# A change to a kernel

A Trainium2 kernel in raw Bass. Each change is traced through the code before it is run; then its result is given, and at the end why.

## The inputs

From the reference program:

~~~python
kernel_name = 'mk_seq_preln_d1_jaxref_r4_0d9228'
~~~

The reference program's inputs, by name, type and shape:

~~~text
L0_attn_x: float32 [2, 2048, 256]
L0_attn_Wq: float32 [256, 256]
L0_attn_bq: float32 [256]
L0_attn_Wk: float32 [256, 256]
L0_attn_bk: float32 [256]
L0_attn_Wv: float32 [256, 256]
L0_attn_bv: float32 [256]
L0_attn_Wo: float32 [256, 256]
L0_attn_bo: float32 [256]
L0_attn_nrope_freq: float32 [1]
L0_ffn_gate_w: float32 [8, 256]
L0_ffn_w_up: float32 [8, 768, 256]
L0_ffn_w_down: float32 [8, 256, 384]
L0_ffn_sg_gate: float32 [384, 256]
L0_ffn_sg_up: float32 [384, 256]
L0_ffn_sg_down: float32 [256, 384]
~~~

## The kernel

This version passes the check below. Parts that the changes do not touch are left out, as marked.

~~~python
import concourse.bass as bass
from concourse import mybir
from contextlib import ExitStack
import numpy as np
def add_ffn_kernel(nc, x, wq, bq, wk, bk, wv, bv, wo, bo, freq, gate_t, experts, out):
    F32, F16, I32, U32 = mybir.dt.float32, mybir.dt.float16, mybir.dt.int32, mybir.dt.uint32
    ALU, ACT, AX = mybir.AluOpType, mybir.ActivationFunctionType, mybir.AxisListType
    ds = bass.ds
    P = 128
    N, D = x.shape
    B, H, HD = 2, 4, 64
    T = N // B
    NT, TB = N // P, T // P
    KD = D // P
    QB = 512
    NQ = T // QB
    NK = T // P
    HP = H // 2
    NBLK = B * NQ * HP
    RH = HD // 4
# ... lines 21 to 27 stand in the diff
    UPW = KD * 2 * FF
    DNW = 3 * D
    EARLY = 6
    CH = 2 * FF
    MT = 256
    SHARED_TILES = N // MT
    S1 = 10
    SLOT_TILES = 2 * N // MT + 7
    SDT = (10000.0 - (1.0 - 17 / 100.0) * 10000.0) * 2.0
    MINB = (1.0 - 17 / 100.0) * 10000.0
    ROT = 2.0 * np.pi / (T - 1)
    ctx = ExitStack()
    with ctx:
        def sb(name, shape, dt):
            return ctx.enter_context(nc.sbuf_tensor(name, shape, dt))
        def sem(name):
            return ctx.enter_context(nc.semaphore(name))
        UP16 = EARLY * UPW * 2
        QK16 = H * T
        wide = sb("wide", [P, UP16 + 4 * QK16 + 2 * TB * D], F16)
        UPC, DNC = NE * UPW * 2, NE * DNW * 2
        w_up = wide[:, 0:UPC]
        w_dn = wide[:, UPC:UPC + DNC]
        xrow = wide[:, UPC + DNC:UPC + DNC + NT * ROW].rearrange("p (t n) -> p t n", t=NT)
        xs = xrow[:, :, 2:ROW]
        K1 = wide[:, UP16:UP16 + QK16].rearrange("p (h t) -> p h t", h=H)
        K2 = wide[:, UP16 + QK16:UP16 + 2 * QK16].rearrange("p (h t) -> p h t", h=H)
        Q1 = wide[:, UP16 + 2 * QK16:UP16 + 3 * QK16].rearrange("p (h t) -> p h t", h=H)
        Q2 = wide[:, UP16 + 3 * QK16:UP16 + 4 * QK16].rearrange("p (h t) -> p h t", h=H)
        V = wide[:, UP16 + 4 * QK16:].bitcast(F32).rearrange("p (t d) -> p t d", t=TB)
        xres = sb("xres", [P, NT, D], F32)
# ... lines 59 to 66 left out
        wqkv = sb("wqkv", [P, 2, KD, 3 * D], F16)
# ... lines 68 to 70 left out
        cos = sb("cos", [P, TB, RH], F32)
        sin = sb("sin", [P, TB, RH], F32)
# ... lines 73 to 85 left out
        ang = stage[:, 0, 0:TB * RH].rearrange("p (t j) -> p t j", t=TB)
        empty_ids = stage[:, 1, 0:SLOT_TILES * MT // P].bitcast(U32)
        wst = ring[:, 0:KD * 3 * D].rearrange("p (k n) -> p k n", k=KD)
# ... lines 89 to 98 left out
        zt = sb("zt", [P, ROW], F16)
# ... lines 100 to 106 left out
        wts = sb("wts", [P, 2, NT], F32)
        exid = sb("exid", [P, SLOT_TILES], I32)
        slots = nc.dram_tensor("slots", (SLOT_TILES * MT, ROW), F16, kind="Internal").ap()
        ytok = nc.dram_tensor("ytok", (2 * N + SLOT_TILES * MT, D), F32, kind="Internal").ap()
# ... lines 111 to 119 left out
        qlps = half(6)[0:HD, 512:1024].rearrange("p (h c) -> p h c", h=H)
        kps = half(7)[:, 0:512].rearrange("p (h c) -> p h c", h=H)
        mtps = half(7).rearrange("p (h c) -> p h c", h=2)
        pvps = banks[6]
        def upc(m, part):
            return w_up[:, ds(m * (4 * FF) + part * 2 * FF, 2 * FF)]
        x_in = [sem(f"x_in{b}") for b in range(B)]; f_in = sem("f_in"); w_in = sem("w_in"); b_in = sem("b_in"); k_in = sem("k_in")
        pset = sem("pset"); dset = sem("dset"); aset = sem("aset"); ln_ready = sem("ln_ready")
        dch = sem("dch"); sums_done = sem("sums_done"); mom = sem("mom"); root = sem("root")
        xn_ready = sem("xn_ready"); xhi_ready = sem("xhi_ready"); xlo_ready = sem("xlo_ready")
        xtp_ready = sem("xtp_ready"); xt_ready = sem("xt_ready")
        qkv_ready = sem("qkv_ready"); qk_ready = sem("qk_ready"); v_ready = sem("v_ready")
        ra_ready = sem("ra_ready"); rope_done = sem("rope_done")
        hi_done = sem("hi_done"); qlo_done = sem("qlo_done"); tr_q = sem("tr_q"); tr_k = sem("tr_k")
        q_stored = sem("q_stored"); k_stored = sem("k_stored")
        a_ready = sem("a_ready"); max_done = sem("max_done"); m8_done = sem("m8_done")
        negm = sem("negm"); mT_ready = sem("mT_ready"); mrow = sem("mrow")
        s_ready = sem("s_ready"); exp_done = sem("exp_done"); pv_done = sem("pv_done")
        pacc = sem("pacc"); dacc = sem("dacc"); accp_free = sem("accp_free")
        den_ready = sem("den_ready"); recip_done = sem("recip_done"); pv_copied = sem("pv_copied")
        ot_ready = sem("ot_ready"); wo_ready = sem("wo_ready"); wo_added = sem("wo_added")
        bo_added = sem("bo_added"); st_in = [sem(f"st_in{s}") for s in range(2)]; wh_done = sem("wh_done"); wl_done = sem("wl_done")
        z_out = sem("z_out"); e_out = sem("e_out"); done = sem("done"); g_in = sem("g_in")
        st2 = sem("st2"); rs2 = sem("rs2"); xn2_ready = sem("xn2_ready"); hi2 = sem("hi2"); lo2 = sem("lo2")
        t2_ready = sem("t2_ready"); xf_ready = sem("xf_ready"); lg_ready = sem("lg_ready"); top_v = sem("top_v")
        top_i = sem("top_i"); lg_kept = sem("lg_kept"); rch = sem("rch"); cnt_in = sem("cnt_in"); cnt = sem("cnt"); ew = sem("ew")
        placed = sem("placed"); routed = sem("routed"); w2_in = [sem(f"w2_in{s}") for s in range(4)]; w2h = sem("w2h"); w2l = sem("w2l")
# ... lines 147 to 153 stand in the diff
            return not (isinstance(k, int) and k < 2)
        def schedule(e, b, *stages):
            def tick(k):
                for ahead, stage_ in stages:
                    if 0 <= k + ahead < TB:
# ... lines 159 to 167 left out
        def row_sums(dve, t):
            nc.vector.bn_stats(stats[:, ds(t, 1), :].rearrange("p a n -> p (a n)"),
                               xres[:, ds(t, 1), :].rearrange("p a d -> p (a d)")).then_inc(sums_done, 1)
        def moments(dve, t, c):
            st, mu, va = stats[:, ds(t, TB), :], mean[:, ds(t, TB)], var[:, :]
            dve.wait_ge(sums_done, c * TB + TB)
            nc.vector.tensor_tensor(dm[:, :], st[:, :, 1], st[:, :, 4], ALU.subtract).then_inc(mom, 1)
            nc.vector.tensor_tensor(mu, st[:, :, 1], st[:, :, 4], ALU.add).then_inc(mom, 1)
            nc.vector.tensor_tensor(va, st[:, :, 2], st[:, :, 5], ALU.add).then_inc(mom, 1)
            dve.wait_ge(mom, c * 7 + 3)
            nc.vector.tensor_tensor(dm[:, :], dm[:, :], dm[:, :], ALU.mult).then_inc(mom, 1)
            nc.vector.tensor_scalar(mu, mu, 0.5, None, ALU.mult).then_inc(mom, 1)
            dve.wait_ge(mom, c * 7 + 5)
            nc.vector.scalar_tensor_tensor(out=va, in0=dm[:, :], scalar=D / 4.0, in1=va,
                                           op0=ALU.mult, op1=ALU.add).then_inc(mom, 1)
            dve.wait_ge(mom, c * 7 + 6)
            nc.vector.tensor_scalar(va, va, 1.0 / D, EPS, ALU.mult, ALU.add).then_inc(mom, 1)
        def moments_root(act, c):
            act.wait_ge(mom, c * 7 + 7)
            nc.scalar.activation(var[:, :], var[:, :], ACT.Sqrt).then_inc(root, 1)
        def moments_end(dve, t, c):
            dve.wait_ge(root, c * 3 + 1)
            nc.vector.reciprocal(var[:, :], var[:, :]).then_inc(root, 1)
            dve.wait_ge(root, c * 3 + 2)
            nc.vector.tensor_copy(rstd[:, ds(t, TB)], var[:, :]).then_inc(root, 1)
            dve.wait_ge(root, c * 3 + 3)
# ... lines 194 to 203 left out
                block(n + q * 2 + 1, b, q, 1, (q + 1, 0), False, m)
                block(n + q * 2 + 2, b, q + 1, 0, (q + 1, 1), True, m + 1)
            block(n + 2 * NQ - 1, b, NQ - 1, 1, None, False, None)
            last(n, b)
        block_ = nc.Block()
        block_.__enter__()
        @block_.sync
        def _(sp):
            for c in range(4):
                sp.dma_start(xres[:, 8 * c:8 * c + 8, :],
                             x[c * 1024:(c + 1) * 1024, :].rearrange("(t p) d -> p t d", p=P)).then_inc(x_in[c // 2], 16)
            for i, w in enumerate((wq, wk, wv)):
                sp.dma_start(wst[:, :, i * D:(i + 1) * D], w.rearrange("(k p) n -> p k n", p=P)).then_inc(w_in, 16)
            sp.dma_start(wo_sb[:, :, :], wo.rearrange("(k p) n -> p k n", p=P)).then_inc(k_in, 16)
            sp.dma_start(gate[:, :, :], gate_t.rearrange("(k p) e -> p k e", p=P)).then_inc(g_in, 16)
            sp.wait_ge(pset, 13)
            zrows = slots.rearrange("(c n p) d -> c p n d", p=P, n=13)
            for c in range(SLOT_TILES * MT // P // 13):
                sp.dma_start(zrows[c], zt[:, :].unsqueeze(1).broadcast_to([P, 13, ROW])).then_inc(z_out, 16)
            sp.wait_ge(z_out, 16 * 6)
            sp.dma_start(slots[:, 0:2].rearrange("(c p) n -> p c n", p=P),
                         empty_ids.bitcast(F16).rearrange("p (c n) -> p c n", n=2)).then_inc(e_out, 16)
            for i in range(2):
                if i == 0:
                    sp.wait_ge(dch, 8)
                else:
                    sp.wait_ge(e_out, 16)
                sp.dma_start(stage[:, i, :], experts[:, i * CH:(i + 1) * CH]).then_inc(st_in[i], 16)
            with sp.Fori(0, EARLY - 1) as i:
                for j in range(2):
                    sp.wait_ge(wl_done, i * 2 + j + 1)
                    sp.dma_start(stage[:, j, :], experts[:, ds((i * 2 + j + 2) * CH, CH)]).then_inc(st_in[j], 16)
        @block_.gpsimd
        def _(pool):
# ... lines 238 to 256 left out
            pool.iota(empty_ids, pattern=[[P, SLOT_TILES * MT // P]], base=2 * N, channel_multiplier=1).then_inc(pset, 1)
# ... lines 258 to 261 left out
            pool.iota(iot[:, SLOT_TILES:SLOT_TILES + 16], pattern=[[MT, 16]], base=0, channel_multiplier=0,
# ... lines 263 to 271 left out
            def rope(b, k, s):
                g = b * TB + k
                X = qk[s].rearrange("p (h c j) -> p h c j", h=2 * H, c=4)[:, :, 2:4, :]
                cb = cos[:, ds(k, 1), :].unsqueeze(2).broadcast_to([P, 2 * H, 2, RH])
                sbb = sin[:, ds(k, 1), :].unsqueeze(2).broadcast_to([P, 2 * H, 2, RH])
                pool.wait_ge(qk_ready, g + 1)
                pool.wait_ge(rope_done, (g) * 2 + AHEAD)
                pool.tensor_tensor(ra, X, cb, ALU.mult).then_inc(ra_ready, 1)
                pool.tensor_tensor(rb, X, sbb, ALU.mult).then_inc(ra_ready, 1)
# ... lines 281 to 283 left out
            def prologue(n, b):
                pool.wait_ge(xn_ready, b * TB + TB)
                bo4 = bo_sb[:, :].unsqueeze(1).broadcast_to([P, 4, D])
                for c in range(4):
                    xs = xres[:, ds(b * TB + 4 * c, 4), :]
                    pool.tensor_tensor(xs, xs, bo4, ALU.add).then_inc(bo_added, 1)
            def block(n, b, q, hp, nxt, add, m):
                pool.wait_ge(accp_free, n + 1)
                for j in range(1, 13):
                    pool.wait_ge(exp_done, n * NK + j + 1)
                    if j == 1:
                        pool.tensor_tensor(accp[:, :, :], Pr[:, 0, :, :], Pr[:, 1, :, :], ALU.add).then_inc(pacc, 1)
                    else:
                        pool.wait_ge(pacc, n * 12 + j - 1 + AHEAD)
                        pool.tensor_tensor(accp[:, :, :], accp[:, :, :], Pr[:, j % 4, :, :], ALU.add).then_inc(pacc, 1)
            pool.wait_ge(dch, 10)
            pool.wait_ge(k_in, 16)
            pool.wait_ge(b_in, 64)
            with pool.Fori(0, B) as b:
                schedule(pool, b, (PROJ, rope))
                blocks(pool, b, prologue, block, lambda n, b: None)
        @block_.scalar
        def _(act):
# ... lines 307 to 311 left out
                              v.rearrange("(a n) -> a n", a=1).broadcast_to([P, D])).then_inc(b_in, 16)
            act.dma_start(bo_sb[:, :], bo.rearrange("(a n) -> a n", a=1).broadcast_to([P, D])).then_inc(b_in, 16)
            act.wait_ge(f_in, 16)
            nc.scalar.activation(sm[:, 1:2], sm[:, 0:1], ACT.Exp, scale=-1.0).then_inc(aset, 1)
            act.wait_ge(dch, 3)
            nc.scalar.activation(sm[:, 5:6], sm[:, 4:5], ACT.Ln).then_inc(aset, 1)
            act.wait_ge(dch, 4)
            nc.scalar.activation(jpos[:, 0:RH], jpos[:, 0:RH], ACT.Exp, scale=-1.0 / RH).then_inc(aset, 1)
            act.wait_ge(dch, 7)
            nc.scalar.activation(sin[:, :, :], sin[:, :, :], ACT.Sin).then_inc(aset, 1)
            act.wait_ge(dch, 8)
            nc.scalar.activation(cos[:, :, :], cos[:, :, :], ACT.Sin).then_inc(aset, 1)
            moments_root(act, 0)
            act.wait_ge(w_in, 48)
            nc.scalar.activation(wqkv[:, 0, :, :], wst, ACT.Copy, scale=WS).then_inc(aset, 1)
            def s1(b, k, s):
                g = b * TB + k
                act.wait_ge(xn_ready, g + 1)
                if reused(k):
                    act.wait_ge(xtp_ready, g - 1)
                nc.scalar.activation(xh[s][:, 0, :], xn[s], ACT.Copy).then_inc(xhi_ready, 1)
            def s1b(b, k, s):
                g = b * TB + k
# ... lines 335 to 337 left out
                nc.scalar.activation(xT[s], xtp[s], ACT.Copy).then_inc(xt_ready, 1)
            def s3(b, k, s):
# ... lines 340 to 343 left out
                nc.scalar.activation(qtok[s].rearrange("p h (a c) -> p h a c", a=2),
                                     qv.unsqueeze(2).broadcast_to([P, H, 2, HD]), ACT.Copy).then_inc(hi_done, 1)
                nc.scalar.activation(ktok[s][:, :, 0:HD], kv, ACT.Copy).then_inc(hi_done, 1)
            def s3b(b, k, s):
                g = b * TB + k
                act.wait_ge(tr_q, g + 1)
                nc.scalar.activation(Q1[:, :, ds(k * P, P)], q1ps, ACT.Copy).then_inc(q_stored, 1)
                nc.scalar.activation(Q2[0:HD, :, ds(k * P, P)], qlps, ACT.Copy).then_inc(q_stored, 1)
            def none(*a):
                pass
            def block(n, b, q, hp, nxt, add, m):
                for kt in range(NK):
# ... lines 356 to 364 left out
                    nc.scalar.activation(Pr[:, kt % 4, :, :], spair(kt % 2), ACT.Exp, scale=HD ** -0.5).then_inc(exp_done, 1)
                    if kt == 5 and m is not None:
                        act.wait_ge(st_in[1 - hp], b * ((NQ - 1) * 16) + (q + (hp == 1)) * 16)
                        nc.scalar.activation(upc(m, 0), stage[:, 1 - hp, :], ACT.Copy, scale=XS_).then_inc(wh_done, 1)
                act.wait_ge(pv_done, n + 1)
                act.wait_ge(ot_ready, n + AHEAD)
                nc.scalar.activation(pvraw[:, :], pvps, ACT.Copy).then_inc(pv_copied, 1)
            with act.Fori(0, B) as b:
                schedule(act, b, (SPLIT, s1), (TURNX, s1b), (SPLITQK, s3), (STORE, s3b))
                blocks(act, b, none, block, lambda n, b: moments_root(act, b + 1))
        @block_.vector
        def _(dve):
            chain = [0]
            def link(ins):
                chain[0] += 1
                ins.then_inc(dch, 1)
                dve.wait_ge(dch, chain[0])
            dve.wait_ge(aset, 1)
            link(nc.vector.tensor_scalar(sm[:, 2:3], sm[:, 1:2], 1.0, None, ALU.add))
            link(nc.vector.reciprocal(sm[:, 3:4], sm[:, 2:3]))
            link(nc.vector.tensor_scalar(sm[:, 4:5], sm[:, 3:4], SDT, MINB, ALU.mult, ALU.add))
            dve.wait_ge(aset, 2)
            dve.wait_ge(pset, 4)
            link(nc.vector.tensor_scalar(jpos[:, 0:RH], jpos[:, 0:RH], sm[:, 5:6], None, ALU.mult))
            dve.wait_ge(aset, 3)
            link(nc.vector.tensor_tensor(ang, jpos[:, RH:RH + TB].unsqueeze(2).broadcast_to([P, TB, RH]),
                                         jpos[:, 0:RH].unsqueeze(1).broadcast_to([P, TB, RH]), ALU.mult))
            PI = 3.1415925
            link(nc.vector.tensor_scalar(sin[:, :, :], ang, -ROT, float(np.pi), ALU.mult, ALU.add))
            link(nc.vector.tensor_scalar(sin[:, :, :], sin[:, :, :], PI, -PI, ALU.min, ALU.max))
            link(nc.vector.tensor_scalar(cos[:, :, :], ang, ROT / 2, PI, ALU.mult, ALU.min))
            dve.wait_ge(aset, 5)
            link(nc.vector.tensor_tensor(cos[:, :, :], cos[:, :, :], cos[:, :, :], ALU.mult))
            link(nc.vector.tensor_scalar(cos[:, :, :], cos[:, :, :], -2.0, 1.0, ALU.mult, ALU.add))
            dve.wait_ge(x_in[0], 32)
            for t in range(TB):
                row_sums(dve, t)
            moments(dve, 0, 0)
            moments_end(dve, 0, 0)
            dve.wait_ge(aset, 6)
            nc.vector.scalar_tensor_tensor(out=wqkv[:, 1, :, :].rearrange("p k n -> p (k n)"),
                                           in0=wst.rearrange("p k n -> p (k n)"), scalar=WS,
                                           in1=wqkv[:, 0, :, :].rearrange("p k n -> p (k n)"),
                                           op0=ALU.mult, op1=ALU.subtract).then_inc(ln_ready, 1)
            dve.wait_ge(ln_ready, 1)
            dve.wait_ge(b_in, 64)
            nc.vector.sem_inc(dacc, 3)
            for ahead in (ot_ready, recip_done, k_stored, wo_added):
                dve.sem_inc(ahead, AHEAD)
            def s1(b, k, s):
# ... lines 415 to 417 left out
                nc.vector.tensor_scalar(xn[s], xres[:, ds(g, 1), :].rearrange("p a d -> p (a d)"),
                                        mean[:, ds(g, 1)], rstd[:, ds(g, 1)], ALU.subtract, ALU.mult).then_inc(xn_ready, 1)
# ... lines 420 to 423 left out
            def s2(b, k, s):
# ... lines 425 to 428 left out
                nc.vector.scalar_tensor_tensor(out=qk[s], in0=banks[2 * s], scalar=1.0 / WS, in1=bias[:, 0:2 * D],
                                               op0=ALU.mult, op1=ALU.add).then_inc(qk_ready, 1)
                nc.vector.scalar_tensor_tensor(out=V[:, ds(k, 1), :].rearrange("p a d -> p (a d)"),
                                               in0=banks[2 * s + 1][:, 0:D], scalar=1.0 / WS,
                                               in1=bias[:, 2 * D:3 * D], op0=ALU.mult, op1=ALU.add).then_inc(v_ready, 1)
# ... lines 434 to 448 left out
            def max_col(n):
# ... lines 450 to 452 left out
                nc.vector.tensor_scalar(mt[:, :, HD:HD + 1], m8[:, :].unsqueeze(2), -1.0, None, ALU.mult).then_inc(negm, 1)
# ... lines 454 to 459 left out
            def normed(n, hp):
                dve.wait_ge(recip_done, n * 4 + AHEAD)
                dve.wait_ge(pv_copied, n + AHEAD)
                nc.vector.tensor_tensor(OT[:, hp, :], pvraw[:, :], recip[:, :], ALU.mult).then_inc(ot_ready, 1)
            def add_out(b, q, r):
                dve.wait_ge(wo_ready, (b * NQ + q) * 2 + r + 1)
                xs = xres[:, ds(b * TB + q * 4 + 2 * r, 2), :]
# ... lines 467 to 472 left out
            def block(n, b, q, hp, nxt, add, m):
                for kt in range(NK):
# ... lines 475 to 486 left out
                    if hp and 8 <= kt < 12:
                        if kt == 8:
                            dve.wait_ge(x_in[1], 32)
                            dve.wait_ge(wo_added, b * (2 * NQ) + AHEAD)
                        row_sums(dve, b * -TB + (q * 4 + (TB + kt - 8)))
# ... lines 492 to 495 left out
                    if kt == 12 and m is not None:
                        dve.wait_ge(wh_done, m + 1)
                        nc.vector.scalar_tensor_tensor(out=upc(m, 1), in0=stage[:, 1 - hp, :], scalar=XS_, in1=upc(m, 0),
                                                       op0=ALU.mult, op1=ALU.subtract).then_inc(wl_done, 1)
# ... lines 500 to 521 left out
        def _(pe):
# ... lines 523 to 601 left out
            def block(n, b, q, hp, nxt, add, m):
                for kt in range(NK):
                    rows = rows_of(kt) if nxt else []
# ... lines 605 to 716 left out
        def _(sp):
            def piece(i, j):
                o = i * (2 * CH) + (2 * EARLY + j) * CH if j < 2 else i * (2 * DNW) + source(j - 2)
                sp.dma_start(st_w[j], experts[:, ds(o, CH)]).then_inc(w2_in[j], 16)
            for j in range(4):
                piece(0, j)
            with sp.Fori(0, LATE // 2 - 1) as i:
                for j in range(4):
                    sp.wait_ge(w2l, i * 4 + (j + 1))
                    piece(i + 1, j)
            for j in range(NE - LATE):
                sp.wait_ge(w2l, 2 * LATE - 4 + j + 1)
                sp.dma_start(st_w[j], experts[:, source(LATE + j):source(LATE + j + 1)]).then_inc(w2_in[j], 16)
# ... lines 730 to 737 left out
        def _(act):
            act.sem_inc(xf_ready, 4)
            def high(t, s):
                act.wait_ge(xn2_ready, t + 1)
                nc.scalar.activation(xs[:, ds(t, 1), 0:D], xn2[s].unsqueeze(1), ACT.Copy).then_inc(hi2, 1)
            def columns(t, s):
                act.wait_ge(t2_ready, t + 1)
                act.wait_ge(lg_ready, t + 1)
                nc.scalar.activation(xf[s], banks[s][:, 0:D].rearrange("p (k c) -> p k c", k=KD), ACT.Copy).then_inc(xf_ready, 1)
            def weights(i, j):
                act.wait_ge(w2_in[j], i * 16 + 16)
                if j < 2:
                    nc.scalar.activation(late(i * 2 + j, 0), st_w[j], ACT.Copy, scale=XS_).then_inc(w2h, 1)
                else:
                    nc.scalar.activation(dnc(i * 2 + (j - 2), 0), st_w[j].rearrange("p (k d) -> p k d", k=3), ACT.Copy,
                                         scale=XS_).then_inc(w2h, 1)
            def rest():
                for j in range(NE - LATE):
                    act.wait_ge(w2_in[j], 16 * (LATE // 2 + 1))
                    nc.scalar.activation(dnc(LATE + j, 0), st_w[j].rearrange("p (k d) -> p k d", k=3), ACT.Copy,
                                         scale=XS_).then_inc(w2h, 1)
            flow(act, [(3, high), (2, columns)], weights=weights, middle=lambda: moments_root(act, 3), rest=rest)
# ... lines 760 to 776 left out
        def _(dve):
            def norm(t, s):
# ... lines 779 to 781 left out
                nc.vector.tensor_scalar(xn2[s], xres[:, ds(t, 1), :].rearrange("p a d -> p (a d)"),
                                        mean[:, ds(t, 1)], rstd[:, ds(t, 1)], ALU.subtract, ALU.mult).then_inc(xn2_ready, 1)
            def split(dst_low, dst_high, src, c):
                dve.wait_ge(w2h, c)
                nc.vector.scalar_tensor_tensor(out=dst_low, in0=src, scalar=XS_, in1=dst_high,
                                               op0=ALU.mult, op1=ALU.subtract).then_inc(w2l, 1)
# ... lines 788 to 793 left out
            def middle():
                moments(dve, TB, 3)
                moments_end(dve, TB, 3)
            def rest():
                for j in range(NE - LATE):
# ... lines 799 to 801 left out
            flow(dve, [(4, norm)], early=lambda t: row_sums(dve, t + TB), weights=weights, middle=middle, rest=rest)
# ... lines 803 to 805 left out
        XT = [part(0, s, 512).bitcast(F16).rearrange("p (a c t) -> p a c t", a=2, c=KD) for s in range(2)]
        SG = [part(1024, s, MT) for s in range(2)]
        HF = [part(1536, s, MT) for s in range(2)]
        HH = [part(2048, s, 384).bitcast(F16).rearrange("p (f t) -> p f t", f=3) for s in range(2)]
        HL = [part(2816, s, 384).bitcast(F16).rearrange("p (f t) -> p f t", f=3) for s in range(2)]
# ... lines 811 to 820 stand in the diff
                up(*at(i, j), (lambda: load(*at(i + 1, j + 1))) if more else None,
                   (lambda: (down(*at(i - 1, j - 1)), evac(*at(i - 1, j - 1)))) if before else None)
# ... lines 823 to 839 stand in the diff
        nothing = lambda *a: None
        moe = nc.Block()
        moe.__enter__()
        @moe.sync
        def _(sp):
            for h in range(2):
                sp.wait_ge(scat[h], 16 * 2 * (NT // 2))
            for j in range(2):
                sp.dma_start(xr[j], slots[j * MT:(j + 1) * MT, :].rearrange("(u p) n -> p u n", p=P)).then_inc(xr_in[j], 16)
            def rows_in(i, j):
                sp.wait_ge(ids_kept, i * 2 + (j + 1))
                sp.dma_start(xr[j], slots[ds((i * 2 + j + 2) * MT, MT), :].rearrange("(u p) n -> p u n", p=P)).then_inc(xr_in[j], 16)
# ... lines 852 to 869 stand in the diff
            pool.wait_ge(e_out, 16)
            ids_of = wide[:, UPC + DNC:UPC + DNC + NT * ROW].bitcast(U32).rearrange("p (t n) -> p t n", t=NT)[:, :, 0]
            TH = NT // 2
            for k in range(2):
                for h in range(2):
                    if k:
                        pool.wait_ge(scat[h], 16 * TH)
                    pool.iota(ids_of[:, h * TH:(h + 1) * TH], pattern=[[2 * P, TH]], base=h * TH * 2 * P + k,
                              channel_multiplier=2).then_inc(ids_set, 1)
                    pool.wait_ge(ids_set, 2 * k + h + 1)
# ... lines 880 to 884 left out
            def keep_ids(t, s, loads):
                pool.wait_ge(xtT, t + (S1 + 1))
                pool.wait_ge(xr_in[s], loads)
                if not (isinstance(t, int) and t < 2):
                    pool.wait_ge(ids_moved, t - 1)
                pool.tensor_tensor(kept[:, s, :].unsqueeze(2), xr[s][:, :, 0:2].bitcast(U32),
                                   zt[:, 0:4].bitcast(U32).unsqueeze(2), ALU.add).then_inc(ids_kept, 1)
            def move_ids(t, s, stores):
                pool.wait_ge(ids_kept, t + 1)
                if not (isinstance(t, int) and t < 1):
                    pool.wait_ge(y_read, t + S1)
                if stores is not None:
                    pool.wait_ge(y_out[s], stores)
                pool.tensor_tensor(ids[:, s, :], kept[:, s, :], zt[:, 0:4].bitcast(U32), ALU.add).then_inc(ids_moved, 1)
            def products_out(s):
                for u in range(2):
                    pool.indirect_dma_start(out=ytok, out_offset=bass.IndirectOffsetOnAxis(ap=ids[:, s, u:u + 1], axis=0),
                                            in_=ys[s][:, u, :], in_offset=None).then_inc(y_out[s], 16)
            keep_ids(0, 0, 16), keep_ids(1, 1, 16), move_ids(0, 0, None)
            keep_ids(2, 0, 32), move_ids(1, 1, None), products_out(0)
            with pool.Fori(0, RT // 2 - 1) as i:
# ... lines 906 to 908 left out
            move_ids(RT - 1, 0, 32 * (RT // 2)), products_out(1)
            pool.wait_ge(y_read, S1 + RT)
            pool.wait_ge(ids_moved, RT)
            products_out(0)
        @moe.scalar
        def _(act):
            def make(shared):
                def load(t, s, c):
                    act.wait_ge(xtT, c + 1)
                    nc.scalar.activation(XT[s], half(4 + s).rearrange("p (a c t) -> p a c t", a=2, c=KD), ACT.Copy).then_inc(xte, 1)
                def up(t, s, c, mid, late_):
                    for f in range(3):
                        act.wait_ge(g_ready, c * 3 + f + 1)
                        nc.scalar.activation(SG[fs(s, f)], banks[fs(s, f)][:, 0:MT], ACT.Silu, scale=1.0 / XS_).then_inc(silu, 1)
                        act.wait_ge(h_ready, c * 3 + f + 1)
                        nc.scalar.activation(HH[s][:, f, :], HF[fs(s, f)], ACT.Copy).then_inc(hh_ready, 1)
                        if f == 0 and mid:
                            mid()
                        if f == 1 and late_:
                            late_()
                def evac(t, s, c):
                    if shared:
                        return
                    act.wait_ge(y_ready, c + 1)
                    act.wait_ge(ids_moved, t + 1)
                    nc.scalar.activation(ys[s], banks[6 + s].rearrange("p (u d) -> p u d", u=2), ACT.Copy).then_inc(y_read, 1)
                return load, up, nothing, evac
            act.wait_ge(rch, 1)
            nc.scalar.activation(edif, dif, ACT.Exp).then_inc(ew, 1)
            tiles(act, *make(True), 0, 0, S1)
            tiles(act, *make(False), 0, S1, RT)
            tiles(act, *make(True), S1, S1 + RT, ST - S1)
        @moe.vector
        def _(dve):
            chain = [0]
            def link(ins):
                chain[0] += 1
                ins.then_inc(rch, 1)
                dve.wait_ge(rch, chain[0])
# ... lines 948 to 953 left out
            link(nc.vector.tensor_tensor(dif, v8[:, :, 1], v8[:, :, 0], ALU.subtract))
            dve.wait_ge(top_i, NT)
            link(nc.vector.tensor_copy(i8f, i8[:, :, 0:2]))
            for k in range(2):
                link(nc.vector.tensor_tensor(oh[k], iot[:, 0:8].unsqueeze(1).broadcast_to([P, NT, 8]),
                                             i8f[:, :, k:k + 1].broadcast_to([P, NT, 8]), ALU.is_equal))
            nc.vector.tensor_tensor(m16.rearrange("p (t e) -> p t e", e=8), oh[0], oh[1], ALU.add).then_inc(cnt_in, 1)
            link(nc.vector.memset(one, 1.0))
            dve.wait_ge(cnt, 1)
            link(nc.vector.tensor_copy(tot, banks[7][:, 0:NT * 8].rearrange("p (t e) -> p e t", e=8)))
            for e in range(8):
                link(nc.vector.tensor_tensor_scan(inc[:, e, :], one, tot[:, e, :], 0.0, ALU.mult, ALU.add))
            link(nc.vector.tensor_tensor(cmp, inc[:, :, NT - 1:NT].broadcast_to([P, 8, 16]),
                                         iot[:, SLOT_TILES:SLOT_TILES + 16].unsqueeze(1).broadcast_to([P, 8, 16]), ALU.is_gt))
            link(nc.vector.tensor_reduce(nt, cmp, AX.X, ALU.add))
            link(nc.vector.tensor_tensor_scan(endt, one[:, 0:8], nt, 0.0, ALU.mult, ALU.add))
            link(nc.vector.tensor_tensor(start, endt, nt, ALU.subtract))
            link(nc.vector.tensor_scalar(start, start, float(MT), None, ALU.mult))
            link(nc.vector.tensor_tensor(inc, inc, tot, ALU.subtract))
            link(nc.vector.tensor_tensor(inc, inc, start.unsqueeze(2).broadcast_to([P, 8, NT]), ALU.add))
            link(nc.vector.tensor_tensor(off, banks[6][:, 0:NT * 8].rearrange("p (t e) -> p t e", e=8),
                                         inc.rearrange("p e t -> p t e"), ALU.add))
            for k in range(2):
                link(nc.vector.tensor_tensor(prod[k], oh[k], off, ALU.mult))
                link(nc.vector.tensor_reduce(posf[:, k, :], prod[k], AX.X, ALU.add))
            link(nc.vector.tensor_copy(pos[:, :, :], posf))
            dve.sem_inc(placed, 1)
            link(nc.vector.tensor_tensor(tcmp, iot[:, 0:SLOT_TILES].unsqueeze(2).broadcast_to([P, SLOT_TILES, 7]),
                                         endt[:, 0:7].unsqueeze(1).broadcast_to([P, SLOT_TILES, 7]), ALU.is_ge))
            link(nc.vector.tensor_reduce(exf, tcmp, AX.X, ALU.add))
            link(nc.vector.tensor_copy(exid[:, :], exf))
            dve.wait_ge(ew, 1)
            link(nc.vector.tensor_scalar(dif, edif, 1.0, None, ALU.add))
            link(nc.vector.reciprocal(dif, dif))
# ... lines 988 to 996 stand in the diff
                        dve.wait_ge(hh_ready, c * 3 + f + 1)
                        nc.vector.tensor_tensor(HL[s][:, f, :], HF[fs(s, f)], HH[s][:, f, :], ALU.subtract).then_inc(hl_ready, 1)
                        if f == 1 and late_:
                            late_()
                def evac(t, s, c):
                    if not shared:
                        return
                    dve.wait_ge(y_ready, c + 1)
                    x2 = xres[:, ds(t * 2, 2), :].rearrange("p u d -> p (u d)")
                    nc.vector.scalar_tensor_tensor(out=x2, in0=banks[6 + s], scalar=XS_ ** -2, in1=x2,
                                                   op0=ALU.mult, op1=ALU.add).then_inc(y_read, 1)
# ... lines 1008 to 1029 stand in the diff
            def make(shared):
                def expert(t):
                    return NE - 1 if shared else pe.value_load(exid[0:1, ds(t, 1)], min_val=0, max_val=NE - 2)
                def load(t, s, c):
                    if not shared:
# ... lines 1035 to 1037 left out
                    for a in range(2):
                        for ch in range(KD):
                            for u in range(2):
                                src = xs[:, ds(t * 2 + u, 1), :].rearrange("p a n -> p (a n)") if shared else xr[s][:, u, 2:ROW]
# ... lines 1042 to 1044 left out
                    m.then_inc(xtT, 1)
                def up(t, s, c, mid, late_):
                    pe.wait_ge(xte, c + 1)
                    e = expert(t)
                    for f in range(3):
                        for gu, sm_ in ((0, g_ready), (1, u_ready)):
                            b_ = banks[2 * gu + fs(s, f)][:, 0:MT]
# ... lines 1052 to 1054 left out
                            for wp, xp in ((0, 0), (0, 1), (1, 0)):
                                for ch in range(KD):
                                    o = ch * 4 * FF + wp * 2 * FF + gu * FF + f * P
                                    m = nc.tensor.matmul(b_, w_up[:, ds(e * (2 * UPW) + o, P)], XT[s][:, xp, ch, :],
# ... lines 1059 to 1065 left out
                def down(t, s, c):
                    e = expert(t)
                    pe.wait_ge(hl_ready, c * 3 + 3)
                    if not (isinstance(c, int) and c < 2):
                        pe.wait_ge(y_read, c - 1)
# ... lines 1071 to 1079 left out
                return load, up, down, nothing
# ... lines 1081 to 1083 left out
            tiles(pe, *make(True), 0, 0, S1)
            pe.wait_ge(routed, 1)
            tiles(pe, *make(False), 0, S1, RT)
            tiles(pe, *make(True), S1, S1 + RT, ST - S1)
        moe.__exit__(None, None, None)
_INS = ["x", "wq", "bq", "wk", "bk", "wv", "bv", "wo", "bo", "freq", "gate_t", "experts"]
def kernel(L0_attn_x, L0_attn_Wq, L0_attn_bq, L0_attn_Wk, L0_attn_bk, L0_attn_Wv, L0_attn_bv, L0_attn_Wo, L0_attn_bo,
# ... lines 1091 to 1096 left out
    D, P = x.shape[-1], 128
    sg = _np.concatenate([_np.asarray(L0_ffn_sg_gate), _np.asarray(L0_ffn_sg_up)], 0)[None]
    up = _np.concatenate([_np.asarray(L0_ffn_w_up), sg], 0)
    up = up.transpose(0, 2, 1).reshape(up.shape[0], D // P, P, -1).transpose(2, 0, 1, 3).reshape(P, -1)
    down = _np.concatenate([_np.asarray(L0_ffn_w_down), _np.asarray(L0_ffn_sg_down)[None]], 0)
    down = down.transpose(0, 2, 1).reshape(down.shape[0], -1, P, D).transpose(2, 0, 1, 3).reshape(P, -1)
    given = dict(x=x.reshape(-1, D), wq=L0_attn_Wq, bq=L0_attn_bq, wk=L0_attn_Wk, bk=L0_attn_bk, wv=L0_attn_Wv,
                 bv=L0_attn_bv, wo=L0_attn_Wo, bo=L0_attn_bo, freq=L0_attn_nrope_freq,
                 gate_t=_np.asarray(L0_ffn_gate_w).T, experts=_np.concatenate([up, down], 1))
# ... lines 1106 to 1115 left out
~~~

## The check

Each version is built for the chip and then run in the instruction-level simulator with its race detector on. The run must end, and the outputs must be finite and agree with the reference within bounds. A version can fail by a data race, a semaphore race, a deadlock, NaN or inf, wrong values, a read of memory that it has not written, or a refusal by the build. The simulator fills memory that was never written with NaN and refuses most reads of bytes that still belong to an earlier tile.

## Change 1, to the kernel above

~~~diff
--- before.py
+++ after.py
@@ -21,7 +21,6 @@
     EPS = 1e-5
     AHEAD = 1
     ROW = 2 + 2 * D
-    GS = 4
     WS = 16.0
     XS_ = 32.0
     NE, FF = 9, 384
@@ -147,7 +146,7 @@
         scat = [sem(f"scat{h}") for h in range(2)]; xr_in = [sem(f"xr_in{s}") for s in range(2)]; xtT = sem("xtT"); xte = sem("xte")
         g_ready = sem("g_ready"); u_ready = sem("u_ready"); silu = sem("silu"); h_ready = sem("h_ready")
         hh_ready = sem("hh_ready"); hl_ready = sem("hl_ready"); y_ready = sem("y_ready"); y_read = sem("y_read")
-        y_out = [sem(f"y_out{s}") for s in range(2)]; gat = [sem(f"gat{s}") for s in range(GS)]; ids_set = sem("ids_set"); ids_kept = sem("ids_kept"); ids_moved = sem("ids_moved")
+        y_out = [sem(f"y_out{s}") for s in range(2)]; gat = [sem(f"gat{g}") for g in range(SHARED_TILES)]; ids_set = sem("ids_set"); ids_kept = sem("ids_kept"); ids_moved = sem("ids_moved")
         comb1 = sem("comb1"); comb2 = sem("comb2")
         NORM, SPLIT, TURNX, PROJ, SPLITQK, STORE = 5, 4, 3, 2, 1, 0
         def reused(k):
@@ -811,10 +810,14 @@
         xr = [stage[:, :, :].rearrange("p a n -> p (a n)").bitcast(F16)[:, s * 2 * ROW:(s + 1) * 2 * ROW]
               .rearrange("p (u n) -> p u n", u=2) for s in range(2)]
         ys = [accd[:, s, :].rearrange("p (u d) -> p u d", u=2) for s in range(2)]
-        gbuf = [wide[:, UPC + DNC + s * 8 * D:UPC + DNC + (s + 1) * 8 * D].bitcast(F32)
-                .rearrange("p (t k d) -> p t k d", t=2, k=2) for s in range(GS)]
+        GROW = 8 * D
+        G0 = 4
+        assert G0 * GROW <= 2 * S1 * ROW and (SHARED_TILES - G0) * GROW <= (NE - 1) * 2 * UPW
+        gbuf = [(wide[:, UPC + DNC + g * GROW:UPC + DNC + (g + 1) * GROW] if g < G0
+                 else w_up[:, (g - G0) * GROW:(g - G0 + 1) * GROW])
+                .bitcast(F32).rearrange("p (t k d) -> p t k d", t=2, k=2) for g in range(SHARED_TILES)]
         ST, RT = SHARED_TILES, SLOT_TILES
-        def tiles(e, load, up, down, evac, t0, c0, n, also=None):
+        def tiles(e, load, up, down, evac, t0, c0, n, written_out=False):
             def at(i, j):
                 return t0 + i, (c0 + j) % 2, c0 + i
             def step(i, j, more=True, before=True):
@@ -823,17 +826,13 @@
             load(*at(0, 0))
             step(0, 0, before=False)
             step(1, 1)
-            if also:
-                also(1)
-            pairs = 0 if also else (n - 3) // 2
+            pairs = 0 if written_out else (n - 3) // 2
             if pairs:
                 with e.Fori(0, pairs) as i:
                     for j in range(2):
                         step(i * 2 + (j + 2), j)
             for k in range(2 * pairs + 2, n):
                 step(k, k, more=k < n - 1)
-                if also:
-                    also(k)
             down(*at(n - 1, n - 1)), evac(*at(n - 1, n - 1))
         def fs(s, f):
             return (s + f) % 2
@@ -852,18 +851,16 @@
             with sp.Fori(0, RT // 2 - 1) as i:
                 rows_in(i, 0), rows_in(i, 1)
             rows_in(RT // 2 - 1, 0)
-            sp.wait_ge(xtT, S1 + RT)
+            sp.wait_ge(y_read, S1 + RT)
             for s in range(2):
                 sp.wait_ge(y_out[s], 32 * ((RT + 1 - s) // 2))
-            for c in range(ST + GS):
-                if c >= GS:
-                    g = c - GS
-                    sp.wait_ge(comb2, 2 * g + 2)
-                    sp.dma_start(out[g * MT:(g + 1) * MT, :].rearrange("(t p) d -> p t d", p=P),
-                                 xres[:, 2 * g:2 * g + 2, :]).then_inc(done, 16)
-                if c < ST:
-                    sp.dma_start(gbuf[c % GS], ytok[c * 2 * MT:(c + 1) * 2 * MT, :]
-                                 .rearrange("(t p k) d -> p t k d", p=P, k=2)).then_inc(gat[c % GS], 16)
+            for g in range(ST):
+                sp.dma_start(gbuf[g], ytok[g * 2 * MT:(g + 1) * 2 * MT, :]
+                             .rearrange("(t p k) d -> p t k d", p=P, k=2)).then_inc(gat[g], 16)
+            for g in range(ST):
+                sp.wait_ge(comb2, 2 * g + 2)
+                sp.dma_start(out[g * MT:(g + 1) * MT, :].rearrange("(t p) d -> p t d", p=P),
+                             xres[:, 2 * g:2 * g + 2, :]).then_inc(done, 16)
             sp.wait_ge(done, 16 * ST)
         @moe.gpsimd
         def _(pool):
@@ -988,9 +985,15 @@
             link(nc.vector.tensor_scalar(wts[:, 0, :], dif, XS_ ** -2, None, ALU.mult))
             link(nc.vector.tensor_tensor(wts[:, 1, :], edif, wts[:, 0, :], ALU.mult))
             dve.sem_inc(routed, 1)
-            def make(shared):
+            def beside(k, f):
+                return max(0, 3 * k + f - 4)
+            def make(shared, more=None):
                 def up(t, s, c, mid, late_):
                     for f in range(3):
+                        if more:
+                            k = c - S1 - RT
+                            for g in range(beside(k, f - 1), beside(k, f)):
+                                more(g)
                         dve.wait_ge(silu, c * 3 + f + 1)
                         dve.wait_ge(u_ready, c * 3 + f + 1)
                         nc.vector.tensor_tensor(HF[fs(s, f)], banks[2 + fs(s, f)][:, 0:MT], SG[fs(s, f)], ALU.mult).then_inc(h_ready, 1)
@@ -1008,22 +1011,18 @@
                 return nothing, up, nothing, evac
             def combine(g):
                 dve.wait_ge(y_read, S1 + RT if g < S1 else g + RT + 1)
-                dve.wait_ge(gat[g % GS], 16 * (g // GS + 1))
+                dve.wait_ge(gat[g], 16)
                 for k in range(2):
                     for u in range(2):
                         t = 2 * g + u
                         if k:
                             dve.wait_ge(comb1, t + 1)
-                        nc.vector.scalar_tensor_tensor(out=xres[:, t, :], in0=gbuf[g % GS][:, u, k, :], scalar=wts[:, k, t:t + 1],
+                        nc.vector.scalar_tensor_tensor(out=xres[:, t, :], in0=gbuf[g][:, u, k, :], scalar=wts[:, k, t:t + 1],
                                                        in1=xres[:, t, :], op0=ALU.mult, op1=ALU.add).then_inc(comb2 if k else comb1, 1)
-            with_tile = {1: (0, 1), 2: (2, 3), 3: (4, 5, 6), 4: (7, 8), 5: (9, 10)}
-            def beside(k):
-                for g in with_tile.get(k, ()):
-                    combine(g)
             tiles(dve, *make(True), 0, 0, S1)
             tiles(dve, *make(False), 0, S1, RT)
-            tiles(dve, *make(True), S1, S1 + RT, ST - S1, beside)
-            for g in range(11, ST):
+            tiles(dve, *make(True, combine), S1, S1 + RT, ST - S1, written_out=True)
+            for g in range(beside(ST - S1, 0), ST):
                 combine(g)
         @moe.tensor
         def _(pe):
~~~

### Trace

1. The diff in order.
 - `GS = 4` goes. `gat` becomes 16 semaphores, `gat0..gat15`.
 - `gbuf` becomes 16 views: g<4 over the `xrow` bytes, g≥4 over the `w_up` bytes. An assert is added.
 - `tiles` loses `also(k)` and gains `written_out`.
 - On sync, the wait on `xtT` becomes a wait on `y_read`. All 16 gathers are issued first, then the 16 `out` stores.
 - On Vector, `up` calls `more(g)` before each f. `beside(k, f)` becomes an index formula, `combine` uses `gbuf[g]` and `gat[g]`, and the tail loop becomes `range(beside(ST - S1, 0), ST)`.

2. Constants. `x[c * 1024:...]` for four c gives N = 4096; H·HD = 256 = D, so KD = 2, NT = 32, TB = 16. ROW = 514, UPW = 2·2·384 = 1536, ST = 4096/256 = 16, S1 = 10, RT = 32+7 = 39. UPC = 9·1536·2 = 27648.

3. Assert and extents. GROW = 2048 fp16 elements. G0·GROW = 8192 ≤ 2·10·514 = 10280. (16−4)·2048 = 24576 ≤ 8·2·1536 = 24576, an exact fit. One view bitcast to fp32 holds 1024 values = 2·2·256, matching `t=2, k=2`. Both conditions hold, so the assert passes.

4. Semaphores. `gat` grows by 12. The printed declarations come to about 117, against the 256 the Trainium skill gives per NeuronCore. `SHARED_TILES` is set before the list. Closed.

5. Does a gather into `w_up` (g≥4) overwrite weights still being read? Shared tiles use `expert` = 8, whose columns start at 8·3072 = 24576. gbuf[15] ends at 12·2048 = 24576, so the shared expert survives. Experts 0..7 are read by `up` for c = 10..48. Sync now waits `y_read` ≥ 49. That value needs the evacuation of c = 48, which waits `y_ready` 49, set by the down product of c = 48 after its `up`. The Trainium skill has matmuls completing in program order. Those reads are therefore finished, and the replaced wait is stronger than `xtT` was for this purpose.

6. Could `y_read` reach 49 through a Vector evacuation of c = 49 ahead of ScalarE's for c = 48? ScalarE finishes `tiles(... False ...)` with `evac(48)` and only afterwards performs `load(49)`, which increments `xte`. TensorE's `up(49)` waits `xte`, and the Vector evacuation of c = 49 comes after that. ScalarE's queue is strict FIFO in the Trainium skill. The count cannot be met by a different increment.

7. `xrow` half: gbuf[0..3] covers 8192 elements, rows 0 to 15. Those rows are read by the scatters and by shared tiles 0..9. The `scat` waits stand earlier on the same sync stream, and tiles 0..9 precede c = 48. Shared tiles 10..15 read rows 20..31, which start past 10280. No overlap.

8. Who writes `gbuf[g]` before it is read? The gather into `gbuf[g]` increments `gat[g]` by 16, and `combine` waits 16. Each semaphore has exactly one DMA, so no partial counts mix. The `ytok` rows are covered by `y_out[0]` ≥ 640 and `y_out[1]` ≥ 608, unchanged (20 and 19 tiles at 32 each). Closed.

9. `combine` calls inside `up`. With `written_out`, `pairs` = 0, so c is a Python integer and k = c − 49 runs 0..5. `beside(k, f)` = max(0, 3k+f−4).
 - k=0: every range is range(0,0).
 - k=1: f=0 and f=1 are empty; f=2 is range(0,1), so g=0.
 - k=2: range(1,2), range(2,3), range(3,4), so g = 1, 2, 3.
 - k=3: g = 4, 5, 6. k=4: g = 7, 8, 9.
 - k=5: f=0 is range(10,11); f=1 is range(11,12); f=2 is range(12,13). So g = 10, 11, 12.
 The ranges join without gaps here, since beside(k,−1) = 3k−5 = beside(k−1,2).

10. Do these calls block too early? combine(10) at k=5, f=0 waits `y_read` 10+39+1 = 50. By then Vector has evacuated c = 49..52, giving 53. combine(11) waits 51 and combine(12) waits 52. The first call, combine(0), waits 49, met by step 6. Its gather needs sync, Pool and ScalarE's finished routed work. These close.

11. The tail: `for g in range(beside(ST - S1, 0), ST)`. ST−S1 = 6 and beside(6, 0) = 18+0−4 = 14, so the tail runs g = 14, 15. Step 9 ended at g = 12. Is g = 13 issued anywhere else? The only other caller is `more(g)`, whose last upper bound is beside(5, 2) = 13, exclusive. The boundary that continues it would be beside(6, −1) = 13, not 14. combine(13) is never emitted.

12. Effect on `comb1`. Each combine adds 2 to `comb1` and waits `comb1` ≥ t+1 with absolute t. After g = 0..12 the value is 26. combine(14) has t = 28, 29: its k=0 pass raises `comb1` to 28, then the k=1 pass at u=0 waits `comb1` ≥ 29. The only incrementer of `comb1` is this Vector stream, now stopped at that wait. The wait can never be met.

13. Effect on sync. After g = 12 the store for g = 13 waits `comb2` ≥ 28, while `comb2` stands at 26. Sync stops there too, and `done` never reaches 256.

14. Weighing. The aliasing of `w_up` and `xrow`, the semaphore counts and the early combines all close. The skipped index is fixed in the Python unrolling and stops Vector on every schedule, before any output could be compared. The missing tile 13 would otherwise mean wrong values, but the run does not end. The forecast is a hang at combine(14)'s wait on `comb1`.

Verdict before the run: it deadlocks (chance of passing: 2 in 100).

### Result

The version deadlocked.

~~~text
DeadlockException: Deadlock detected!
simulate(): machine quiescent with 7 timeline(s) still parked — deadlock:
  Core 0: DVE waits for an instruction of its own.
  The program has branches, so an instruction said to be still to come may never run.
  Core 0: DVE is stuck at I-7110 (TensorScalarPtr, kernel.py:1020): comb1 (Sem215) is 28 and must be >= 29. DVE I-7115 (TensorScalarPtr, kernel.py:1020) would add 1, but comes 3 instructions after this wait, on the same engine; 1 more instruction would add to it.
  Core 0: PL is stuck at I-9582 (EventSemaphore, just after kernel.py:898): barrier_Pool_Activation_PE_DVE_SP_gather (Sem96) is 2 and must be >= 4. SP I-9579 (Drain, just after kernel.py:862) would add 1, but comes 4 instructions after I-5858, where SP is stuck; 1 more instruction would add to it.
  Core 0: PE is stuck at I-9576 (EventSemaphore, just after kernel.py:1075): barrier_Pool_Activation_PE_DVE_SP_release (Sem97) is 0 and must be >= 1. PL I-9583 (EventSemaphore) would add 4, but comes 1 instruction after I-9582, where PL is stuck.
  Core 0: ACT is stuck at I-9574 (EventSemaphore, just after kernel.py:921): barrier_Pool_Activation_PE_DVE_SP_release (Sem97) is 0 and must be >= 1. PL I-9583 (EventSemaphore) would add 4, but comes 1 instruction after I-9582, where PL is stuck.
  Core 0: SP is stuck at I-5858 (DMACopy, kernel.py:862): comb2 (Sem216) is 26 and must be >= 28. DVE I-7110 (TensorScalarPtr, kernel.py:1020) would add 1, but DVE is stuck at it; 3 more instructions would add to it.
~~~

## Trying a fix

Steps 11 and 12 found this fault: `comb1` at 28, needing 29, is Vector at `combine(14)` after index 13 was skipped. `comb2` at 26, needing 28, is sync's store for g = 13, as in step 13. The parked barriers follow from these two waits.

~~~diff
--- before.py
+++ after.py
@@ -1023,5 +1023,5 @@
             tiles(dve, *make(False), 0, S1, RT)
             tiles(dve, *make(True, combine), S1, S1 + RT, ST - S1, written_out=True)
-            for g in range(beside(ST - S1, 0), ST):
+            for g in range(beside(ST - S1, -1), ST):
                 combine(g)
         @moe.tensor
~~~

The tail now starts at beside(6, -1) = 13, where the last call inside `up` ended, so g runs 0 to 15 once each. `comb1` reaches 28 before the waits for 27 and 28 and ends at 32, as does `comb2`; `done` reaches 256. `combine(13)` waits for `y_read` 53, and Vector's evacuations have brought it to 55. No buffer or semaphore changes. The remaining risk is a race or wrong value that the hang hid. Chance of passing: 93 in 100.

The patched version passed the check.

The pass bears out the skipped index and, now that the run ends, the aliased buffers and final outputs under the race detector and the comparison; the patched version was not run on a chip. The patch cures the fault: the tail starts at the last exclusive bound. It gives up no overlap and no part of the change.

## Why change 1 failed

The deciding rule is in the code: the waits count by absolute index, so each g has to be combined once, in order, and the tail has to start where the last range in `up` stopped. Before the change a written table ended at 10 and its tail began at 11, with no gap. A chip would hang too (not run); the Trainium skill's page on debugging hangs lists unsatisfiable semaphore waits as a cause.

The trace in hindsight. The forecast was right, and by the real cause. Step 11 decided it, and steps 12 and 13 gave the counts at which Vector and sync stopped. Step 5 rests in part on left-out lines, since the increment of `y_ready` in `down` is not printed. Step 7 is loose in one detail: rows 0 to 15 are read by shared tiles 0..7, since tile t reads rows 2t and 2t+1; its conclusion stands. The deadlocked run showed that the waits of the combines before `combine(14)` were met, as step 10 held, but it never reached the comparison of outputs. The patched version did, and its pass supports steps 5 to 8 on the aliasing of `w_up` and `xrow`.

To carry over. When a range of indices is split between a main loop and a tail, check that the tail starts exactly at the last exclusive bound the main loop used. Where waits count by absolute index, only these calls raise the count and the next call's wait needs the skipped call's increments, one skipped index hangs the next call.
